# A change to a kernel

A Trainium2 kernel in Tile. Each change is traced through the code before it is run; then its result is given, and at the end why.

## The inputs

The reference program's inputs, by name, type and shape:

~~~text
L0_attn_x: float32 [4, 512, 256]
L0_attn_Wq_down: float32 [256, 48]
L0_attn_q_norm_w: float32 [48]
L0_attn_Wq_up: float32 [48, 2048]
L0_attn_Wq_rope: float32 [256, 1024]
L0_attn_Wkv_down: float32 [256, 64]
L0_attn_kv_norm_w: float32 [64]
L0_attn_Wk_up: float32 [64, 2048]
L0_attn_Wv_up: float32 [64, 2048]
L0_attn_Wk_rope: float32 [256, 1024]
L0_attn_Wout: float32 [2048, 256]
L0_ffn_gate_w: float32 [16, 256]
L0_ffn_W1: float32 [16, 176, 256]
L0_ffn_W2: float32 [16, 256, 176]
L0_ffn_W3: float32 [16, 176, 256]
L0_ffn_Ws1: float32 [352, 256]
L0_ffn_Ws2: float32 [256, 352]
L0_ffn_Ws3: float32 [352, 256]
L0_c: float32 [4, 256]
L0_wmod: float32 [256, 1536]
~~~

## The kernel

This version passes the check below. Parts that the changes do not touch are left out, as marked.

~~~python
from collections import deque
from contextlib import ExitStack
import numpy as np
import concourse.bass as bass
import concourse.tile as tile
from concourse import mybir
from concourse.bass import ts
from concourse.masks import make_identity
from concourse._compat import with_exitstack
F32 = mybir.dt.float32
I32 = mybir.dt.int32
AF = mybir.ActivationFunctionType
ALU = mybir.AluOpType
AX = mybir.AxisListType
PSUM = bass.MemoryType.PSUM
DRAM = bass.MemoryType.DRAM
P = 128
B, S, D = 4, 512, 256
NT = S // P
KD = D // P
H, HD, RD = 16, 128, 64
NPAIR = H // 2
DQ, DKV = 48, 64
E, I = 16, 176
NG, TOPG, TOPK = 4, 2, 4
SH = 2 * I
NB = B * NT
T = B * S
# ... lines 29 to 40 stand in the diff
AHEAD = 3
MW = (3, 7)
THETA = 10000.0
SCALE = (HD + RD) ** -0.5
SWAP = [i ^ 1 for i in range(32)]
@with_exitstack
def adaln_block(ctx: ExitStack, tc: tile.TileContext, a: dict):
    nc = tc.nc
    const = ctx.enter_context(tc.tile_pool(name="const", bufs=1))
    ident = const.tile([P, P], F32, name="ident")
    make_identity(nc, ident)
# ... lines 52 to 63 stand in the diff
    nc.vector.memset(half, -0.5)
    dram = ctx.enter_context(tc.tile_pool(name="dram", bufs=1, space=DRAM))
    xs = dram.tile([XS, ROW], F32, name="xs")
    ys = dram.tile([T * TOPK, D], F32, name="ys")
    modd = dram.tile([B, 4, D], F32, name="modd")
    h2d = dram.tile([B, P, KD, S], F32, name="h2d")
    tabs = [dram.tile([n, 2], I32, name=f"tab{i}") for i, n in enumerate((EARLY, NTILE - EARLY))]
    used = dram.tile([1, E], I32, name="used")
    rdd = dram.tile([B * NPAIR, 2 * NT, P], F32, name="rdd")
    fill = const.tile([P, ROW], F32, name="fill")
    taken = const.tile([P, E], F32, name="taken")
    psum = ctx.enter_context(tc.tile_pool(name="psum", bufs=2, space=PSUM))
    one = ctx.enter_context(tc.tile_pool(name="one", bufs=1))
    mw0 = ctx.enter_context(tc.tile_pool(name="mw0", bufs=MW[0]))
    x_dram = a["x"].rearrange("b (t p) d -> p (b t) d", p=P)
    out_dram = a["out"].rearrange("b (t p) d -> p (b t) d", p=P)
    def rsqrt(out, var, n):
        nc.gpsimd.tensor_tensor(out, var, half[:, 0:n], ALU.pow)
    def norm(pool, b, name, tag, out):
        st = pool.tile([P, NT, 6], F32, tag="st", name=f"st_{name}")
        mv = pool.tile([P, NT, 2], F32, tag="mv", name=f"mv_{name}")
# ... lines 85 to 92 stand in the diff
        rsqrt(rs, ve, NT)
# ... lines 94 to 101 stand in the diff
            )
            if t % 2:
                yield
    routed = {}
    rows = {}
    def spread(b):
        rows[b] = one.tile([P, 3, D], F32, tag="rows", name=f"rows_{b}")
        nc.sync.dma_start(rows[b], modd[b : b + 1, 0:3, :].to_broadcast([P, 3, D]))
    def rank(name, s, n, out):
        r = one.tile([P, NT, n], F32, tag="rk", name=f"rk_{name}")
        out.append(r)
        for t in range(0, NT, 2):
            shape = [P, 2, n, n]
# ... lines 115 to 129 stand in the diff
            yield
    def route(b):
        xn = []
        yield from norm(one, b, f"f{b}", "xn", xn)
        xn = xn[0]
        h2T = one.tile([P, KD, S], F32, tag="h2T", name=f"h2T_{b}")
        engine = nc.gpsimd if b < B - 1 else nc.vector
# ... lines 137 to 153 stand in the diff
                nc.tensor.matmul(
                    pg[:, t, :], h2T[:, k, ts(t, P)], gw[:, k, :],
                    start=(k == 0), stop=(k == KD - 1),
                )
        yield
        s = one.tile([P, NT, E], F32, tag="s", name=f"s_{b}")
# ... lines 160 to 170 stand in the diff
        yield from rank(f"g{b}", gs, NG, gm)
        gm = gm[0]
        nc.vector.tensor_scalar(gm, gm, float(TOPG), None, ALU.is_lt)
        ms = one.tile([P, NT, E], F32, tag="ms", name=f"ms_{b}")
        nc.vector.tensor_tensor(
            ms.rearrange("p t (g e) -> p t g e", g=NG),
            s.rearrange("p t (g e) -> p t g e", g=NG),
            gm.unsqueeze(3).to_broadcast([P, NT, NG, E // NG]), ALU.mult,
        )
        r = []
        yield from rank(f"e{b}", ms, E, r)
# ... lines 182 to 198 stand in the diff
            sv[:, :, 0, :], pp, first.unsqueeze(1).to_broadcast([P, NT, E]), ALU.add
        )
        nc.vector.tensor_tensor(sel, sel, s, ALU.mult)
        tot = one.tile([P, NT], F32, tag="tot", name=f"tot_{b}")
        nc.vector.tensor_reduce(tot, sel, AX.X, ALU.add)
        rt = one.tile([P, NT], F32, tag="rt", name=f"rt_{b}")
        nc.vector.reciprocal(rt, tot)
        nc.vector.tensor_tensor(
            sv[:, :, 1, :], sel, rt.unsqueeze(2).to_broadcast([P, NT, E]), ALU.mult
        )
        yield
        shape = [P, NT, TOPK, E]
        eq = one.tile(shape, F32, tag="eq", name=f"eqk_{b}")
        nc.vector.tensor_tensor(
# ... lines 213 to 228 stand in the diff
                if b < B - 1:
                    h = one.tile([P, 2, ROW], F32, tag="hr", name=f"hr_{b}_{t}_{k2}", bufs=2)
# ... lines 231 to 238 stand in the diff
                        out=xs[:, :],
                        out_offset=bass.IndirectOffsetOnAxis(ap=si[:, t, k2 + k : k2 + k + 1], axis=0),
                        in_=h[:, k, :], in_offset=None, bounds_check=XS - 1, oob_is_err=False,
                    )
                    tc.declare_no_dep(i.ins, group="scatter", reason="each row is written once")
                    tc.add_to_no_dep_group("scatter", i.ins)
                    tc.declare_no_dep(i.ins, group="pad", reason="those rows are no token's")
                    if b == B - 1:
                        tc.add_to_no_dep_group("late", i.ins)
                yield
        if b == B - 2:
            yield from schedule(0)
    def schedule(late):
        n_tiles = NTILE - EARLY if late else EARLY
        pn = psum.tile([P, E], F32, tag="st", bufs=4, name=f"pn_{late}")
        nc.tensor.matmul(pn, ones, run, start=True, stop=True)
        yield
        def small(name, w, dt=F32):
            return one.tile([P, w], dt, tag=f"sch_{name}", name=f"{name}_{late}")
        v = nc.vector
        ni = small("ni", E, I32)
# ... lines 260 to 266 stand in the diff
        v.tensor_copy(n, ni)
        if late:
            v.tensor_tensor(n, n, taken, ALU.subtract)
        m = one.tile([P, E, E], F32, tag="gr", name=f"m_{late}")
        v.tensor_tensor(m, before, n.unsqueeze(1).to_broadcast([P, E, E]), ALU.mult)
        yield
        starts = small("starts", E)
        v.tensor_reduce(starts, m, AX.X, ALU.add)
        ends = small("ends", E)
        v.tensor_tensor(ends, starts, n, ALU.add)
        done = small("done", E + 1)
        v.memset(done[:, 0:1], 1.0)
        v.tensor_scalar(done[:, 1:], ends, number, None, ALU.is_le)
        er = small("er", 2)
        v.tensor_reduce(er[:, 0:1], done[:, 1:], AX.X, ALU.add)
        yield
        its = small("its", E)
        v.tensor_tensor(its, done[:, 0:E], done[:, 1:], ALU.subtract)
        if late:
            v.tensor_tensor(starts, starts, taken, ALU.subtract)
        else:
            v.tensor_scalar(taken, starts, -1.0, float(EARLY), ALU.mult, ALU.add)
            v.tensor_scalar(taken, taken, 0.0, None, ALU.max)
            v.tensor_tensor(taken, taken, n, ALU.min)
        v.tensor_tensor(its, its, starts, ALU.mult)
        past = small("past", 1)
        v.tensor_reduce(past, its, AX.X, ALU.add)
        yield
        v.tensor_tensor(past, number, past, ALU.subtract)
        v.tensor_scalar(past, past, float(P), None, ALU.mult)
        v.scalar_tensor_tensor(er[:, 1:2], er[:, 0:1], float(CAP), past, ALU.mult, ALU.add)
        v.tensor_scalar(er[:, 1:2], er[:, 1:2], float(E * CAP), None, ALU.min)
# ... lines 299 to 314 stand in the diff
            tc.add_to_no_dep_group("late", d.ins)
    order = ExitStack()
    order.enter_context(
        tc.manual_schedule(engines={getattr(mybir.EngineType, e) for e in ("PE", "DVE", "Activation", "SP")})
    )
    with ExitStack() as actx:
        aw = actx.enter_context(tc.tile_pool(name="aw", bufs=1))
        big = actx.enter_context(tc.tile_pool(name="big", bufs=2))
        tmp = actx.enter_context(tc.tile_pool(name="tmp", bufs=2))
        wdown = aw.tile([P, KD, DKV + DQ], F32, name="wdown")
# ... lines 325 to 328 left out
        cq = aw.tile([P, NT, P], F32, name="cq")
        wvo = aw.tile([P, NPAIR, D], F32, name="wvo")
        qn = aw.tile([DQ, 1], F32, name="qn")
        kvn = aw.tile([P, 1], F32, name="kvn")
        cT = aw.tile([P, KD, B], F32, name="cT")
        sc = aw.tile([P, KD, B], F32, name="sc")
        kb = [aw.tile([P, 2, S], F32, name=f"kb{i}") for i in range(2)]
        ckT = aw.tile([P, S], F32, name="ckT")
        wm = a["wmod"].rearrange("(k p) n -> p k n", p=P)
        room = tmp.tile([P, 4, KD, 2 * D], F32, tag="et", name="room", bufs=1)
        wmod = [room[:, i] for i in range(3)]
        wk = room[:, 3].rearrange("p k n -> p (k n)").rearrange("p (h r) -> p h r", r=DKV)
        wq = one.tile([P, H, DQ], F32, tag="h2T", name="wq")
        wv = [one.tile([P, H // 2, DKV], F32, tag="hr", name=f"wv{i}", bufs=2) for i in range(2)]
        wo = tmp.tile([P, H, D], F32, tag="a", name="wo")
        nc.sync.dma_start(cT, a["cT"].rearrange("(k p) b -> p k b", p=P))
        nc.sync.dma_start(x[:, 0:NT, :], x_dram[:, 0:NT, :])
        nc.sync.dma_start(wmod[0], wm[:, :, 0 : 2 * D])
        nc.sync.dma_start(wdown, a["wdown"].rearrange("(k p) n -> p k n", p=P))
        nc.sync.dma_start(kvn, a["kvn"])
# ... lines 349 to 357 left out
        nc.sync.dma_start(wo, a["wo"].rearrange("(h p) d -> p h d", p=P))
        nc.vector.memset(run, 0.0)
        nc.gpsimd.memset(wqk, 0.0)
        nc.gpsimd.memset(cq, 0.0)
        def rest():
            for i in range(2):
                nc.sync.dma_start(wmod[1 + i], wm[:, :, (2 + 2 * i) * D : (4 + 2 * i) * D])
# ... lines 365 to 371 stand in the diff
            pm = psum.tile([P, 4, B], F32, tag="st", bufs=4, name="pm")
            for m in range(4):
                for k in range(KD):
                    nc.tensor.matmul(
                        pm[:, m, :], wmod[0][:, k, ts(m, P)], sc[:, k, :],
                        start=(k == 0), stop=(k == KD - 1),
                    )
            nc.vector.tensor_copy(modT, pm)
            nc.vector.tensor_scalar(modT[:, 2:4, :], modT[:, 2:4, :], 1.0, None, ALU.add)
        def absorb():
            for g in range(2):
                pq = psum.tile([DQ, NPAIR, DKV], F32, tag="st", bufs=4, name=f"pwqk_{g}")
# ... lines 384 to 388 left out
                nc.vector.tensor_scalar(
                    wqk[0:DQ, ts(g, NPAIR // 2), :].rearrange("p j (i r) -> p (j i) r", i=2),
                    pq, qn, SCALE, ALU.mult, ALU.mult,
                )
        def gates():
            for g in range(NPAIR // 2):
                pv = psum.tile([P, 2, D], F32, tag="st", bufs=4, name=f"pwvo_{g}")
# ... lines 396 to 402 left out
                nc.vector.tensor_scalar(wvo[:, ts(g, 2), :], pv, kvn, None, ALU.mult)
            mod = one.tile([B, 4, D], F32, tag="h2T", name="mod")
            for i in range(2):
                pg = psum.tile([B, 2, D], F32, tag="st", bufs=4, name=f"pg_{i}")
# ... lines 407 to 413 left out
            nc.vector.tensor_scalar(mod[:, 2], mod[:, 2], 1.0, None, ALU.add)
            for i in (0, 3):
                yield
                g = mod[:, i]
                sign = tmp.tile([B, D], F32, tag="sign", name=f"sign_{i}", bufs=1)
                nc.vector.tensor_scalar(sign, g, 0.0, 2.0, ALU.is_ge, ALU.mult)
                nc.vector.tensor_scalar(sign, sign, -1.0, None, ALU.add)
                nc.vector.tensor_tensor(g, g, sign, ALU.mult)
                nc.vector.scalar_tensor_tensor(g, g, 0.25, sign, ALU.max, ALU.mult)
            nc.sync.dma_start(modd, mod)
            nc.sync.dma_start(fill, a["fill"])
            nc.sync.dma_start(xs[E * CAP : XS, :], fill)
        st = {}
        def down(b):
            hT = big.tile([P, KD, S], F32, tag="hT", name=f"hT_{b}")
            d = st[b] = dict(hT=hT, qb={}, ctxT={})
# ... lines 430 to 435 stand in the diff
                    nc.tensor.transpose(pt[:, ts(t, P)], xn[:, t, ts(k, P)], ident)
                yield
# ... lines 438 to 444 stand in the diff
                    nc.tensor.matmul(
                        pd[:, t, :], hT[:, k, ts(t, P)], wdown[:, k, :],
                        start=(k == 0), stop=(k == KD - 1),
                    )
            yield
# ... lines 450 to 482 stand in the diff
        def keys(i):
            for s in range(2):
                r = slice(s * 64, s * 64 + 64)
                nc.gpsimd.tensor_copy(kb[i][r, s, :], ckT[r, :])
        def turned(b, j, which):
            d = st[b]
            if which == "q":
                d["qb"][j] = big.tile([P, 2, S], F32, tag="qb", name=f"qb_{b}_{j}")
            w, dst = (wqr, d["qb"][j]) if which == "q" else (wkr, kb[j % 2])
            pp = psum.tile([P, S], F32, tag="proj", name=f"pp{which}_{b}_{j}")
            for k in range(KD):
                nc.tensor.matmul(
                    pp, w[:, k, ts(j, P)], d["hT"][:, k, :], start=(k == 0), stop=(k == KD - 1)
                )
            t0 = tmp.tile([P, S], F32, tag="t0", name=f"t0{which}_{b}_{j}", bufs=1)
            nc.scalar.copy(t0, pp)
            def after():
                t1 = tmp.tile([P, S], F32, tag="t1", name=f"t1{which}_{b}_{j}", bufs=1)
                nc.gpsimd.tensor_tensor(t1, t0, rope[:, 0, :], ALU.mult)
                t2 = tmp.tile([P, S], F32, tag="t2", name=f"t2{which}_{b}_{j}", bufs=1)
                nc.vector.tensor_tensor(t2, pp, rope[:, 1, :], ALU.mult)
                t3 = tmp.tile([P, S], F32, tag="t3", name=f"t3{which}_{b}_{j}")
                nc.vector.stream_shuffle(t3, t2, SWAP)
                nc.gpsimd.tensor_tensor(dst[64:128, 0, :], t1[64:128, :], t3[64:128, :], ALU.add)
                nc.gpsimd.tensor_tensor(dst[0:64, 1, :], t1[0:64, :], t3[0:64, :], ALU.add)
            return after
        def absorbed(b, j):
            d = st[b]
            qb = d["qb"][j]
            pa = psum.tile([P, S], F32, tag="proj", name=f"pa_{b}_{j}")
            nc.tensor.matmul(pa, wqk[:, j, :], d["cqT"], start=True, stop=True)
            nc.scalar.copy(qb[0:64, 0, :], pa[0:64, :])
            nc.scalar.copy(qb[64:128, 1, :], pa[64:128, :])
        def score(b, j, slot):
            s, t = divmod(slot, NT)
            pc = psum.tile([P, S], F32, tag="st", bufs=4, name=f"psc_{b}_{j}_{slot}")
            nc.tensor.matmul(
                pc, st[b]["qb"][j][:, s, ts(t, P)], kb[j % 2][:, s, :], start=True, stop=True
            )
            return pc
        def soft(g, slot, pc):
            nm = tmp.tile([P, 1], F32, tag="nm", name=f"nm_{g}_{slot}", bufs=4)
            nc.vector.tensor_reduce(nm, pc, AX.X, ALU.max, negate=True)
            if slot == 0:
                den[g] = tmp.tile([P, 2 * NT], F32, tag="den", name=f"den_{g}", bufs=2)
                at[g] = tmp.tile([P, NT, 2, NT, NT, 32], F32, tag="a", name=f"a_{g}")
            if g < LASTP:
                e = tmp.tile([P, S], F32, tag="e", name=f"e_{g}_{slot}", bufs=4)
            else:
                e = at[g].rearrange("p l s h t j -> p (l s h t j)")[:, ts(slot, S)]
            nc.scalar.activation(e, pc, AF.Exp, bias=nm, accum_out=den[g][:, slot : slot + 1])
            es[g, slot] = e
            def after():
                s, t = divmod(slot, NT)
                if g == LASTP:
                    rd = tmp.tile([P, 1], F32, tag="rd1", name=f"rd_{g}_{slot}", bufs=4)
                    nc.vector.reciprocal(rd, den[g][:, slot : slot + 1])
                    nc.vector.tensor_scalar(e, e, rd, None, ALU.mult)
                    return
                nc.vector.transpose(
                    at[g][:, :, s, :, t, :].rearrange("p l h j -> p h l j"),
                    e.rearrange("p (h l j) -> p h l j", l=NT, j=32),
                )
                if slot == 2 * NT - 1:
                    move(g)
            return after
        def move(g):
# ... lines 550 to 553 left out
            for q in range(NT):
                for l in range(NT):
                    nc.sync.dma_start(
                        et[g][ts(l, 32), q].rearrange("p s h n -> p (s h n)"),
                        at[g][ts(q, 32), l].rearrange("p s h t j -> p (s h t j)"),
                    )
        def everywhere(g):
            pr = psum.tile([2 * NT, P], F32, tag="st", bufs=4, name=f"prd_{g}")
            nc.tensor.transpose(pr, rds[g], ident)
            rdT = tmp.tile([2 * NT, P], F32, tag="rdT", name=f"rdT_{g}", bufs=1)
            rdb[g] = tmp.tile([P, S], F32, tag="rdb", name=f"rdb_{g}", bufs=1)
            def after():
                nc.scalar.copy(rdT, pr)
                nc.sync.dma_start(rdd[g], rdT)
                for s in range(2):
                    nc.sync.dma_start(
                        rdb[g][ts(s, 64), :],
                        rdd[g, ts(s, NT), :].rearrange("t p -> (t p)").unsqueeze(0).to_broadcast([64, S]),
                    )
            return after
        def flip(g, s, k, vector):
            pt = psum.tile([P, S], F32, tag="st", bufs=4, name=f"ptr_{g}_{s}_{k}")
# ... lines 576 to 583 left out
            else:
                nc.scalar.copy(out, pt)
        def values(g):
            b, j = pairs[g]
            d = st[b]
            cx = psum.tile([P, S], F32, tag="proj", name=f"cx_{g}")
            for k in range(NT):
                for s in range(2):
                    nc.tensor.matmul(
                        cx[s * 64 : s * 64 + 64, :].rearrange("p (q n) -> p q n", q=NT),
                        d["ckv"][:, k, 0, :], et[g][:, :, s, k, :],
                        start=(k == 0), stop=(k == NT - 1),
                    )
            def after():
# ... lines 598 to 602 left out
                else:
                    nc.vector.tensor_tensor(
                        out, v, rdb[g].rearrange("p (t q j) -> p q t j", q=NT, j=32), ALU.mult
                    )
            return after
        def project(g, t):
            b, j = pairs[g]
            d = st[b]
            if (j, t) == (0, 0):
                d["po"] = [
                    psum.tile([P, 2, D], F32, tag=f"po{t2}", bufs=1, name=f"po_{b}_{t2}")
# ... lines 614 to 623 left out
                start=False, stop=(j == NPAIR - 1 and t % 2 == 1),
            )
            if j == NPAIR - 1 and t % 2:
                o = one.tile([P, 2, D], F32, tag=("gr", "eq")[t2], name=f"o_{b}_{t2}")
                nc.vector.tensor_tensor(
                    o, d["po"][t2], rows[b][:, 0, :].unsqueeze(1).to_broadcast([P, 2, D]), ALU.mult
                )
# ... lines 631 to 657 stand in the diff
        turned_k = turned(0, 0, "k")
        for _ in first_down:
            pass
        turned_k()
        keys(0)
        absorbed(0, 0)
        rest()
        steps["route"].append(gates())
        pairs = [(b, j) for b in range(B) for j in range(NPAIR)]
        LASTP = len(pairs) - 1
        den, at, es, et, rds, rdb = {}, {}, {}, {}, {}, {}
        then_do = []
        ahead = None
        for g, (b, j) in enumerate(pairs):
            then = pairs[g + 1] if g < LASTP else None
            for slot in range(2 * NT):
                if (j, slot) == (2 if b == 0 else 0, 0) and b + 1 < B:
                    steps["down"].append(down(b + 1))
                if (j, slot) == (2, 1) and b:
                    steps["route"].append(route(b - 1))
                if (j, slot) == (6, 0):
                    spread(b)
                todo, then_do = then_do, []
                pc = ahead or score(b, j, slot)
                ahead = None
                turn = soft(g, slot, pc)
                for f in todo:
                    f()
                then_do.append(turn)
                if slot == 0 and g > 1:
# ... lines 688 to 695 stand in the diff
                        keys(0)
                if then is not None:
                    if slot == 1:
                        then_do.insert(0, turned(*then, "k"))
                    if slot == 2:
# ... lines 701 to 712 stand in the diff
            f()
        values(LASTP - 1)()
        step_all("route")
        for k in range(NT):
            for s in range(2):
                flip(LASTP, s, k, s == 1)
            project(LASTP - 1, k)
# ... lines 720 to 723 left out
    mt = ctx.enter_context(tc.tile_pool(name="mt", bufs=2))
    found = {}
    def look_up(i):
        late = int(i >= EARLY)
        at = i - EARLY * late
        n = min(AHEAD, (NTILE - EARLY if late else EARLY) - at)
        _, v = nc.values_load_multi_w_load_instructions(
            tabs[late][at : at + n, :].rearrange("i c -> (i c)").unsqueeze(0),
            engines=[mybir.EngineType.SP], min_val=0, max_val=E * CAP,
            skip_runtime_bounds_check_because="both are clamped where they are computed",
        )
        for k in range(n):
            e = nc.s_assert_within(
                v[2 * k], 0, E - 1, skip_runtime_bounds_check_because="clamped where it is computed"
            )
            found[i + k] = e, v[2 * k + 1]
    def load(i):
        late = int(i >= EARLY)
        if i not in found:
            look_up(i)
        e, r = found.pop(i)
        pool = mw0 if i % sum(MW) < MW[0] else mw
        we = pool.tile([P, KD * 2 * I], F32, tag="we", name=f"we_{i}")
        nc.sync.dma_start(we, a["we"][bass.ds(e, 1)].rearrange("o p n -> p (o n)"))
        wl = pool.tile([I2, 2 * D], F32, tag="wl", name=f"wl_{i}")
        nc.sync.dma_start(wl, a["wl"][bass.ds(e, 1)].rearrange("o p n -> p (o n)"))
        xt = pool.tile([P, ROW], F32, tag="xt", name=f"xt_{i}")
        d = nc.sync.dma_start(xt, xs[bass.ds(r, P), :])
        if not late:
            tc.declare_no_dep(d.ins, group="late", reason="the last batch's rows come behind these")
            tc.add_to_no_dep_group("early", d.ins)
        return xt, we, wl
    def turn(xt, i):
        px = psum.tile([P, KD, P], F32, tag="st", bufs=4, name=f"px_{i}")
# ... lines 758 to 762 left out
    def hidden(i, xT, we):
        ph = psum.tile([P, 2 * I], F32, tag="proj", name=f"ph_{i}")
# ... lines 765 to 771 left out
        nc.vector.tensor_tensor(g, g, ph[:, I:], ALU.mult)
        return g
    def back(i, g):
        pg = psum.tile([I2, 2, P], F32, tag="st", bufs=4, name=f"pgT_{i}")
# ... lines 776 to 778 left out
        nc.scalar.copy(gT, pg)
        return gT
    def output(i, gT, xt, we, wl):
        py = psum.tile([P, D], F32, tag=f"po{i % 2}", bufs=1, name=f"py_{i}")
        for f in range(2):
            nc.tensor.matmul(py, gT[:, f, :], wl[:, ts(f, D)], start=(f == 0), stop=(f == 1))
        y = mt.tile([P, D], F32, tag="y", name=f"y_{i}", bufs=12)
        nc.scalar.activation(y, py, AF.Copy, scale=xt[:, D : D + 1])
        s = nc.gpsimd.indirect_dma_start(
            out=ys[:, :],
            out_offset=bass.IndirectOffsetOnAxis(ap=xt[:, D + 1 : D + 2].bitcast(I32), axis=0),
            in_=y, in_offset=None, bounds_check=T * TOPK - 1, oob_is_err=False,
        )
        tc.declare_no_dep(s.ins, group="out", reason="each row is written once")
        tc.add_to_no_dep_group("out", s.ins)
    loaded, turned, g = {}, {}, {}
    ws13 = mt.tile([P, KD, 2 * SH], F32, name="ws13", bufs=1)
    ws2 = mt.tile([P, NFS, D], F32, name="ws2", bufs=1)
    gb = mt.tile([P, B, D], F32, name="gb", bufs=1)
    h2T = []
    late_rows = [mt.tile([P, TOPK, ROW], F32, tag=f"h{t}", name=f"hl_{t}", bufs=1) for t in range(NT)]
    last = route(B - 1)
    for i in range(-2, NTILE):
        if i + 2 < NTILE:
            loaded[i + 2] = load(i + 2)
            turned[i + 2] = turn(loaded[i + 2][0], i + 2)
        if i >= 0:
            gT = back(i, g.pop(i))
        if 0 <= i + 1 < NTILE:
            g[i + 1] = hidden(i + 1, turned.pop(i + 1), loaded[i + 1][1])
        if i >= 0:
# ... lines 810 to 816 stand in the diff
            nc.sync.dma_start(ws13, a["ws13"].rearrange("(k p) n -> p k n", p=P))
            nc.sync.dma_start(
                ws2[:, 0 : NFS - 1, :], a["ws2"][0 : (NFS - 1) * P, :].rearrange("(f p) d -> p f d", p=P)
            )
            nc.sync.dma_start(ws2[0:LASTS, NFS - 1, :], a["ws2"][(NFS - 1) * P : SH, :])
            nc.sync.dma_start(gb, modd[:, 3, :].unsqueeze(0).to_broadcast([P, B, D]))
            for b in range(B):
                h2T.append(mt.tile([P, KD, S], F32, tag=f"h{b}", name=f"h2_{b}", bufs=1))
                nc.sync.dma_start(h2T[b], h2d[b])
    order.close()
    def combine(t):
        yt = mt.tile([P, TOPK, D], F32, tag="yt", name=f"yt_{t}", bufs=4)
        nc.sync.dma_start(
            yt, ys[t * P * TOPK : (t + 1) * P * TOPK, :].rearrange("(p k) d -> p k d", k=TOPK)
        )
        nc.vector.tensor_tensor(yt[:, 0:2, :], yt[:, 0:2, :], yt[:, 2:4, :], ALU.add)
        nc.gpsimd.tensor_tensor(yt[:, 0, :], yt[:, 0, :], yt[:, 1, :], ALU.add)
        nc.vector.tensor_tensor(yt[:, 0, :], yt[:, 0, :], gb[:, t // NT, :], ALU.mult)
        nc.gpsimd.tensor_tensor(x[:, t, :], x[:, t, :], yt[:, 0, :], ALU.add)
    def shared(b):
        gs = []
        for f in range(NFS):
            m = P if f < NFS - 1 else LASTS
            p = [psum.tile([P, S], F32, tag=("st", "proj")[i], bufs=(4, 2)[i], name=f"ps{i}_{b}_{f}") for i in range(2)]
            for i in range(2):
                for k in range(KD):
                    nc.tensor.matmul(
                        p[i][0:m, :], ws13[:, k, i * SH + f * P : i * SH + f * P + m], h2T[b][:, k, :],
                        start=(k == 0), stop=(k == KD - 1),
                    )
            g = mt.tile([P, S], F32, tag="sg", name=f"sg_{b}_{f}", bufs=6)
            nc.scalar.activation(g[0:m, :], p[0][0:m, :], AF.Silu)
            nc.vector.tensor_tensor(g[0:m, :], g[0:m, :], p[1][0:m, :], ALU.mult)
            gs.append(g)
        for t in range(NT):
            pz = psum.tile([P, D], F32, tag="st", bufs=4, name=f"pz_{b}_{t}")
# ... lines 853 to 857 left out
            z = mt.tile([P, D], F32, tag="z", name=f"z_{b}_{t}", bufs=4)
            nc.vector.tensor_tensor(z, pz, gb[:, b, :], ALU.mult)
            nc.vector.tensor_tensor(z, z, x[:, b * NT + t, :], ALU.add)
            nc.sync.dma_start(out_dram[:, b * NT + t, :], z)
    for b in range(B):
# ... lines 863 to 865 left out
def _rope_tables():
    f32 = np.float32
    freqs = f32(1.0) / f32(THETA) ** (np.arange(0, RD, 2, dtype=f32) / f32(RD))
    ang = np.outer(np.arange(S, dtype=f32), freqs.astype(f32)).astype(f32).astype(np.float64)
    cos = np.repeat(np.cos(ang).T, 2, axis=0)
    sin = np.repeat(np.sin(ang).T, 2, axis=0)
    sin[1::2] *= -1.0
    both = np.stack([np.tile(cos, (2, 1)), np.tile(sin, (2, 1))], axis=1)
    return np.ascontiguousarray(both.astype(f32))
def kernel(**inputs):
    import concourse.bacc as bacc
    from concourse.bass_utils import run_bass_kernel_spmd
    v = {k: np.asarray(t) for k, t in inputs.items()}
    def swap_pairs(w):
        return w.reshape(D, NPAIR, 2, RD)[:, :, ::-1].reshape(D, H * RD)
    w13 = np.concatenate([v["L0_ffn_W1"], v["L0_ffn_W3"]], axis=1).transpose(0, 2, 1)
    w2 = v["L0_ffn_W2"].transpose(0, 2, 1)
    fill = np.zeros((P, ROW), np.float32)
    fill[:, D + 1] = np.full(P, NOWHERE, np.int32).view(np.float32)
    token = np.arange(T, dtype=np.int32).reshape(NB, P).T
    arrays = {
# ... lines 887 to 889 left out
        "wdown": np.concatenate([v["L0_attn_Wkv_down"], v["L0_attn_Wq_down"]], axis=1),
        "qn": v["L0_attn_q_norm_w"].reshape(DQ, 1),
        "kvn": np.tile(v["L0_attn_kv_norm_w"], 2).reshape(P, 1),
        "wqr": swap_pairs(v["L0_attn_Wq_rope"]),
        "wkr": swap_pairs(v["L0_attn_Wk_rope"]),
        "wqT": v["L0_attn_Wq_up"].T,
        "wkT": v["L0_attn_Wk_up"].T,
        "wvT": v["L0_attn_Wv_up"].T,
        "wo": v["L0_attn_Wout"],
        "gw": v["L0_ffn_gate_w"].T,
        "ws13": np.concatenate([v["L0_ffn_Ws1"], v["L0_ffn_Ws3"]]).T,
        "ws2": v["L0_ffn_Ws2"].T,
# ... lines 902 to 916 stand in the diff
    nc = bacc.Bacc("TRN2", target_bir_lowering=False, num_devices=1)
    aps = {
        k: nc.dram_tensor(f"in_{k}", t.shape, mybir.dt.from_np(t.dtype), kind="ExternalInput").ap()
        for k, t in arrays.items()
    }
    aps["out"] = nc.dram_tensor("out_x", (B, S, D), F32, kind="ExternalOutput").ap()
    with tile.TileContext(nc) as tc:
# ... lines 924 to 926 left out
~~~

## The check

Each version is built for the chip and then run in the instruction-level simulator with its race detector on. The run must end, and the outputs must be finite and agree with the reference within bounds. A version can fail by a data race, a semaphore race, a deadlock, NaN or inf, wrong values, a read of memory that it has not written, or a refusal by the build. The simulator fills memory that was never written with NaN and refuses most reads of bytes that still belong to an earlier tile. Tile gives a tile its slot at its first write; tiles of one tag take their slots in the order in which the code first writes them, while other ready work may be reordered; a deadlock over slots is found when the kernel is built. The race detector takes semaphore waits and drains, with what follows from them, as order. Queue order serves between TensorE's matmuls and transposes, except in the row-tile case below; on another engine it does not order a compute instruction's write after an earlier compute instruction's read, whatever the distance. It also counts as data races, when nothing orders them, two engines on one PSUM bank and 32-partition quadrant, reads included; two matmuls from different row tiles of one tiling mode into one bank and quadrant; and two Pool instructions in which different Q7 cores both read or both write the same 16 partitions, the cores being counted from each operand's start partition. A wait on an engine's compute instruction covers its earlier compute instructions. Most reads of SBUF or PSUM bytes last written under another tensor's name are refused, padding included.

## Change 1, to the kernel above

~~~diff
--- before.py
+++ after.py
@@ -29,12 +29,15 @@
 I2 = I // 2
 NFS = (SH + P - 1) // P
 LASTS = SH - (NFS - 1) * P
+LAG = 2
 CAP = T + P
 XS = E * CAP + P
 NTILE = (T * TOPK + E * (P - 1)) // P
 EARLY = -((E * (P - 1) - (T - S) * TOPK) // P)
 ROW = D + 2
 NOWHERE = 1 << 20
+BIG = 2.0**60
+TINY = 2.0**-120
 LN_EPS = 1e-5
 RMS_EPS = 1e-6
 ROUTE_STEPS = 2
@@ -52,12 +55,13 @@
     x = const.tile([P, B * NT, D], F32, name="x")
     gw = const.tile([P, KD, E], F32, name="gw")
     before = const.tile([P, E, E], F32, name="before")
+    tie = const.tile([P, E, E], F32, name="tie")
     tri = const.tile([P, P], F32, name="tri")
     ones = const.tile([P, P], F32, name="ones")
     kth = const.tile([P, TOPK, E], F32, name="kth")
     first = const.tile([P, E], F32, name="first")
     number = const.tile([P, 1], F32, name="number")
-    dest = const.tile([P, NB, TOPK], I32, name="dest")
+    dest = const.tile([P, NB, TOPK, 2], I32, name="dest")
     modT = const.tile([P, 4, B], F32, name="modT")
     run = const.tile([P, E], F32, name="run")
     half = const.tile([P, 2 * NT], F32, name="half")
@@ -85,8 +89,7 @@
         for t in range(NT):
             nc.vector.bn_stats(st[:, t, :], x[:, b * NT + t, :])
             nc.vector.bn_aggr(mv[:, t, :], st[:, t, :])
-            if t == 1:
-                yield
+            yield
         ve = pool.tile([P, NT], F32, tag="ve", name=f"ve_{name}")
         nc.vector.tensor_scalar(ve, mv[:, :, 1], LN_EPS, None, ALU.add)
         rs = pool.tile([P, NT], F32, tag="rs", name=f"rs_{name}")
@@ -94,8 +97,9 @@
         nb = pool.tile([P, NT], F32, tag="nb", name=f"nb_{name}")
         xn = pool.tile([P, NT, D], F32, tag=tag, name=f"xn_{name}")
         out.append(xn)
-        yield
+        yield LAG
         nc.vector.scalar_tensor_tensor(nb, mv[:, :, 0], -1.0, rs, ALU.mult, ALU.mult)
+        yield
         for t in range(NT):
             nc.scalar.activation(
                 xn[:, t, :], x[:, b * NT + t, :], AF.Identity, bias=nb[:, t : t + 1], scale=rs[:, t : t + 1]
@@ -115,15 +119,12 @@
             sj = s[:, t : t + 2].unsqueeze(2).to_broadcast(shape)
             si = s[:, t : t + 2].unsqueeze(3).to_broadcast(shape)
             gr = one.tile(shape, F32, tag="gr", name=f"gr_{name}_{t}")
-            eq = one.tile(shape, F32, tag="eq", name=f"eq_{name}_{t}")
-            nc.vector.tensor_tensor(gr, sj, si, ALU.is_gt)
-            nc.vector.tensor_tensor(eq, sj, si, ALU.is_equal)
+            nc.vector.tensor_tensor(gr, sj, si, ALU.subtract)
             if n > NG:
                 yield
             nc.vector.tensor_tensor(
-                eq, eq, before[:, 0:n, 0:n].unsqueeze(1).to_broadcast(shape), ALU.mult
-            )
-            nc.vector.tensor_tensor(gr, gr, eq, ALU.add)
+                gr, gr, tie[:, 0:n, 0:n].unsqueeze(1).to_broadcast(shape), ALU.is_gt
+            )
             if n > NG:
                 yield
             nc.vector.tensor_reduce(r[:, t : t + 2], gr, AX.X, ALU.add)
@@ -137,17 +138,15 @@
         for t in range(NT):
             engine.tensor_tensor(xn[:, t, :], xn[:, t, :], rows[b][:, 2, :], ALU.mult)
             engine.tensor_tensor(xn[:, t, :], xn[:, t, :], rows[b][:, 1, :], ALU.add)
-            if b == B - 1 or t % 2:
-                yield
-        yield
+            yield LAG if t == NT - 1 else 0
         for k in range(KD):
             pt = psum.tile([P, S], F32, tag="st", bufs=4, name=f"pf_{b}_{k}")
             for t in range(NT):
                 nc.tensor.transpose(pt[:, ts(t, P)], xn[:, t, ts(k, P)], ident)
             yield
             nc.scalar.copy(h2T[:, k, :], pt)
-        nc.sync.dma_start(h2d[b], h2T)
-        yield
+            yield LAG * k
+        nc.scalar.dma_start(h2d[b], h2T)
         pg = psum.tile([P, NT, E], F32, tag="st", bufs=4, name=f"pgate_{b}")
         for t in range(NT):
             for k in range(KD):
@@ -160,11 +159,12 @@
         if b < B - 1:
             nc.scalar.activation(s, pg, AF.Exp, scale=-1.0)
             yield
-            nc.vector.tensor_scalar(s, s, 1.0, None, ALU.add)
+            nc.vector.tensor_scalar(s, s, 1.0, 1.0 / BIG, ALU.add, ALU.mult)
             nc.vector.reciprocal(s, s)
         else:
             nc.scalar.activation(s, pg, AF.Sigmoid)
-        yield
+            yield
+            nc.vector.tensor_scalar(s, s, BIG, None, ALU.mult)
         gs = one.tile([P, NT, NG], F32, tag="gs", name=f"gs_{b}")
         nc.vector.tensor_reduce(gs, s.rearrange("p t (g e) -> p t g e", g=NG), AX.X, ALU.max)
         gm = []
@@ -182,17 +182,23 @@
         r = r[0]
         sel = one.tile([P, NT, E], F32, tag="sel", name=f"sel_{b}")
         nc.vector.tensor_scalar(sel, r, float(TOPK), None, ALU.is_lt)
-        upto = one.tile([P, NT + 1, E], F32, tag="upto", name=f"upto_{b}")
-        nc.vector.tensor_copy(upto[:, 0, :], run)
-        for t in range(NT):
-            nc.vector.tensor_tensor(upto[:, t + 1, :], upto[:, t, :], sel[:, t, :], ALU.add)
-        nc.vector.tensor_copy(run, upto[:, NT, :])
+        yield LAG
+        pp = psum.tile([P, NT, E], F32, tag="st", bufs=4, name=f"ppos_{b}")
+        nc.tensor.matmul(pp, tri, sel, start=True, stop=False)
+        nc.tensor.matmul(
+            pp, ones, run.unsqueeze(1).to_broadcast([P, NT, E]), start=False, stop=False
+        )
+        for t in range(NT - 1):
+            nc.tensor.matmul(
+                pp[:, t + 1 :, :], ones, sel[:, t, :].unsqueeze(1).to_broadcast([P, NT - 1 - t, E]),
+                start=False, stop=(t == NT - 2),
+            )
+        yield
+        sums = one.tile([P, E], F32, tag="sums", name=f"sums_{b}")
+        nc.vector.tensor_reduce(sums, sel.rearrange("p t e -> p e t"), AX.X, ALU.add)
+        nc.vector.tensor_tensor(run, run, sums, ALU.add)
         if b == B - 1:
             yield from schedule(1)
-        yield
-        pp = psum.tile([P, NT, E], F32, tag="st", bufs=4, name=f"ppos_{b}")
-        nc.tensor.matmul(pp, tri, sel, start=True, stop=False)
-        nc.tensor.matmul(pp, ones, upto[:, 0:NT, :], start=False, stop=True)
         yield
         sv = one.tile([P, NT, 2, E], F32, tag="sv", name=f"sv_{b}")
         nc.vector.tensor_tensor(
@@ -213,16 +219,20 @@
             eq, r.unsqueeze(2).to_broadcast(shape), kth.unsqueeze(1).to_broadcast(shape),
             ALU.is_equal,
         )
-        sw = one.tile([P, 2, NT, TOPK], F32, tag="sw", name=f"sw_{b}")
+        yield
+        sw = one.tile([P, NT, TOPK], F32, tag="sw", name=f"sw_{b}")
+        to = dest[:, b * NT : (b + 1) * NT]
         for i in range(2):
             m = one.tile(shape, F32, tag="gr", name=f"mk_{b}_{i}")
             nc.vector.tensor_tensor(
                 m, eq, sv[:, :, i, :].unsqueeze(2).to_broadcast(shape), ALU.mult
             )
-            nc.vector.tensor_reduce(sw[:, i], m, AX.X, ALU.add)
+            nc.vector.tensor_reduce(
+                (sw, to[:, :, :, 0].bitcast(F32))[i], m, AX.X, ALU.add
+            )
             yield
         si = one.tile([P, NT, TOPK], I32, tag="si", name=f"si_{b}", bufs=2)
-        nc.vector.tensor_copy(si, sw[:, 0])
+        nc.vector.tensor_copy(si, sw)
         yield
         for t in range(NT):
             for k2 in range(0, TOPK, 2):
@@ -231,8 +241,7 @@
                 else:
                     h = late_rows[t][:, k2 : k2 + 2, :]
                 nc.scalar.copy(h[:, :, 0:D], xn[:, t, :].unsqueeze(1).to_broadcast([P, 2, D]))
-                nc.vector.tensor_copy(h[:, :, D], sw[:, 1, t, k2 : k2 + 2])
-                nc.vector.tensor_copy(h[:, :, D + 1].bitcast(I32), dest[:, b * NT + t, k2 : k2 + 2])
+                nc.vector.tensor_copy(h[:, :, D:].bitcast(I32), to[:, t, k2 : k2 + 2, :])
                 yield "scatter"
                 for k in range(2):
                     i = nc.gpsimd.indirect_dma_start(
@@ -260,7 +269,6 @@
         if late:
             ui = small("ui", E, I32)
             v.tensor_tensor(ui, pn, first, ALU.add)
-            nc.sync.dma_start(used, ui[0:1, :])
         v.tensor_scalar(ni, pn, float(P - 1) if late else 0.0, None, ALU.add)
         v.tensor_scalar(ni, ni, 7, None, ALU.arith_shift_right)
         n = small("n", E)
@@ -299,16 +307,19 @@
         v.tensor_scalar(er[:, 0:1], er[:, 0:1], float(E - 1), None, ALU.min)
         ei = small("ei", 2, I32)
         v.tensor_copy(ei, er)
-        nc.sync.dma_start(tabs[late], ei[0:n_tiles, :])
+        yield LAG
+        nc.scalar.dma_start(tabs[late], ei[0:n_tiles, :])
+        if late:
+            nc.scalar.dma_start(used, ui[0:1, :])
     def pad(g):
         _, v = nc.values_load_multi_w_load_instructions(
             used[:, ts(g, NT)], engines=[mybir.EngineType.SP], min_val=0, max_val=E * CAP,
             skip_runtime_bounds_check_because="at most T tokens choose an expert",
         )
         for i, r in enumerate(v):
-            to = xs[bass.ds(r, P - 1), :]
+            to = xs[bass.ds(r, P), :]
             to = bass.AP(to.tensor, to.offset, to.ap, dep_tracking_offset=(NT * g + i) * CAP * ROW)
-            d = nc.sync.dma_start(to, fill[0 : P - 1, :])
+            d = nc.sync.dma_start(to, fill)
             tc.declare_no_dep(d.ins, group="scatter", reason="these rows are no token's")
             tc.declare_no_dep(d.ins, group="early", reason="early tiles hold tokens alone")
             tc.add_to_no_dep_group("pad", d.ins)
@@ -365,7 +376,7 @@
             for b in range(1, B):
                 nc.sync.dma_start(x[:, ts(b, NT), :], x_dram[:, ts(b, NT), :])
             nc.sync.dma_start(gw, a["gw"].rearrange("(k p) n -> p k n", p=P))
-            for t, n in ((before, "before"), (tri, "tri"), (ones, "ones"), (kth, "kth"), (first, "first"), (number, "number"), (dest, "dest")):
+            for t, n in ((before, "before"), (tie, "tie"), (tri, "tri"), (ones, "ones"), (kth, "kth"), (first, "first"), (number, "number"), (dest, "dest")):
                 nc.sync.dma_start(t, a[n])
         def modulate():
             nc.scalar.activation(sc, cT, AF.Silu)
@@ -430,6 +441,7 @@
             xn = []
             yield from norm(one, b, f"a{b}", "xn", xn)
             xn = xn[0]
+            yield LAG
             for k in range(KD):
                 pt = psum.tile([P, S], F32, tag="st", bufs=4, name=f"pt_{b}_{k}")
                 for t in range(NT):
@@ -438,7 +450,7 @@
                 nc.scalar.activation(
                     hT[:, k, :], pt, AF.Identity, bias=modT[:, k, b : b + 1], scale=modT[:, 2 + k, b : b + 1]
                 )
-            yield
+            yield LAG
             pd = psum.tile([P, NT, DKV + DQ], F32, tag="st", bufs=4, name=f"pd_{b}")
             for t in range(NT):
                 for k in range(KD):
@@ -450,33 +462,37 @@
             cr = one.tile([P, NT, DKV + DQ], F32, tag="cr", name=f"cr_{b}")
             nc.scalar.copy(cr, pd)
             yield
-            sq = one.tile([P, NT, DKV + DQ], F32, tag="sq", name=f"sq_{b}")
+            sq = one.tile([P, NT, DKV + DQ], F32, tag="eq", name=f"sq_{b}")
             nc.vector.tensor_tensor(sq, cr, cr, ALU.mult)
             yield
             ss = one.tile([P, 2, NT], F32, tag="ss", name=f"ss_{b}")
             nc.vector.tensor_reduce(ss[:, 0, :], sq[:, :, 0:DKV], AX.X, ALU.add)
             nc.vector.tensor_reduce(ss[:, 1, :], sq[:, :, DKV:], AX.X, ALU.add)
+            yield
             nc.vector.tensor_scalar(ss[:, 0, :], ss[:, 0, :], 1.0 / DKV, RMS_EPS, ALU.mult, ALU.add)
             nc.vector.tensor_scalar(ss[:, 1, :], ss[:, 1, :], 1.0 / DQ, RMS_EPS, ALU.mult, ALU.add)
             rr = one.tile([P, 2, NT], F32, tag="rr", name=f"rr_{b}")
             rsqrt(rr.rearrange("p c t -> p (c t)"), ss.rearrange("p c t -> p (c t)"), 2 * NT)
-            yield
+            yield LAG
             ckv = d["ckv"] = big.tile([P, NT, 2, DKV], F32, tag="ckv", name=f"ckv_{b}")
-            rk = rr[:, 0, :].unsqueeze(2).to_broadcast([P, NT, DKV])
-            for i in range(2):
-                nc.vector.tensor_tensor(ckv[:, :, i, :], cr[:, :, 0:DKV], rk, ALU.mult)
-            yield
+            shape = [P, NT, 2, DKV]
+            nc.vector.tensor_tensor(
+                ckv, cr[:, :, 0:DKV].unsqueeze(2).to_broadcast(shape),
+                rr[:, 0, :].unsqueeze(2).unsqueeze(3).to_broadcast(shape), ALU.mult,
+            )
+            yield
+            nc.vector.tensor_tensor(
+                cq[:, :, 0:DQ], cr[:, :, DKV:], rr[:, 1, :].unsqueeze(2).to_broadcast([P, NT, DQ]), ALU.mult
+            )
+            yield LAG
             pk = psum.tile([P, S], F32, tag="st", bufs=4, name=f"pk_{b}")
             for t in range(NT):
                 nc.tensor.transpose(pk[:, ts(t, P)], ckv[:, t].rearrange("p i r -> p (i r)"), ident)
-            nc.vector.tensor_tensor(
-                cq[:, :, 0:DQ], cr[:, :, DKV:], rr[:, 1, :].unsqueeze(2).to_broadcast([P, NT, DQ]), ALU.mult
-            )
-            yield
+            yield
+            nc.scalar.activation(ckT, pk, AF.Copy, scale=kvn)
             pc = psum.tile([P, S], F32, tag="st", bufs=4, name=f"pc_{b}")
             for t in range(NT):
                 nc.tensor.transpose(pc[:, ts(t, P)], cq[:, t, :], ident)
-            nc.scalar.activation(ckT, pk, AF.Copy, scale=kvn)
             yield
             cqT = d["cqT"] = big.tile([P, S], F32, tag="cqT", name=f"cqT_{b}")
             nc.scalar.copy(cqT, pc)
@@ -631,27 +647,31 @@
                 xb = x[:, b * NT + 2 * t2 : b * NT + 2 * t2 + 2, :]
                 nc.gpsimd.tensor_tensor(xb, xb, o, ALU.add)
         steps = {"down": deque(), "route": deque()}
-        held = {}
-        def step(kind, free=True):
+        ready = {"down": (0, None), "route": (0, None)}
+        def step(kind, now, free=True):
             q = steps[kind]
             while q:
-                if held.get(kind) and not free:
-                    return
+                at, held = ready[kind]
+                if now < at or held and not free:
+                    return False
                 try:
-                    held[kind] = next(q[0])
-                    return
+                    n = next(q[0])
+                    ready[kind] = (now + 1 + n, None) if isinstance(n, int) else (now + 1, n)
+                    return True
                 except StopIteration:
-                    held[kind] = None
-                    q.popleft()
+                    ready[kind] = now, None
+                    q.popleft(); print("END", kind, now/8)
+            return False
         def step_all(kind):
             while steps[kind]:
-                step(kind)
+                step(kind, 1 << 20)
+                ready[kind] = 0, None
         first_down = down(0)
-        for _ in range(5):
+        for _ in range(10):
             next(first_down)
         modulate()
         nc.gpsimd.tensor_scalar(wqr, wqr, SCALE, None, ALU.mult)
-        for _ in range(4):
+        for _ in range(2):
             next(first_down)
         turned(0, 0, "q")()
         absorb()
@@ -688,8 +708,6 @@
                     ahead = score(b, j, 1)
                     then_do.append(values(g - 2))
                 if slot == 1:
-                    if g:
-                        then_do.append(everywhere(g - 1))
                     if j == 0:
                         keys(1)
                     if j == NPAIR - 1 and then:
@@ -701,12 +719,17 @@
                         then_do.insert(0, turned(*then, "q"))
                     if slot == 3:
                         absorbed(*then)
+                if slot == 3 and g:
+                    then_do.append(everywhere(g - 1))
                 if slot >= NT and g > 1:
                     project(g - 2, slot - NT)
-                if steps["down"]:
-                    step("down")
-                else:
-                    step("route", slot not in (1, 2, 3))
+                now = 2 * NT * g + slot
+                step("down", now)
+                step("route", now, slot not in (1, 2, 3))
+                if g == 0 and slot % 2:
+                    step("route", now + 1)
+                if b == B - 1 and slot == 6:
+                    step("route", now + 1)
             if j == NPAIR - 2:
                 step_all("down")
         for f in then_do:
@@ -810,7 +833,8 @@
             output(i, gT, *loaded.pop(i))
         if i >= 0:
             for _ in range(ROUTE_STEPS):
-                next(last, None)
+                if next(last, None):
+                    break
         if EARLY - 8 <= i < EARLY - 8 + E // NT:
             pad(i - EARLY + 8)
         if i == EARLY + sum(MW):
@@ -902,15 +926,14 @@
         "we": np.concatenate([w13[:, :P], w13[:, P:]], axis=2),
         "wl": np.concatenate([w2[:, :I2], w2[:, I2:]], axis=2),
         "rope": _rope_tables(),
-        "before": np.ascontiguousarray(
-            np.broadcast_to(np.tril(np.ones((E, E), np.float32), -1), (P, E, E))
-        ),
+        "before": np.broadcast_to(np.tril(np.ones((E, E), np.float32), -1), (P, E, E)),
+        "tie": np.broadcast_to(np.tril(np.full((E, E), -TINY, np.float32), -1), (P, E, E)),
         "tri": np.triu(np.ones((P, P), np.float32), 1),
         "ones": np.ones((P, P), np.float32),
         "kth": np.broadcast_to(np.arange(TOPK, dtype=np.float32)[:, None], (P, TOPK, E)),
         "first": np.broadcast_to(np.arange(E, dtype=np.float32) * CAP, (P, E)),
         "number": np.arange(P, dtype=np.float32).reshape(P, 1),
-        "dest": token[:, :, None] * TOPK + np.arange(TOPK, dtype=np.int32),
+        "dest": np.stack([np.zeros((P, NB, TOPK), np.int32), token[:, :, None] * TOPK + np.arange(TOPK, dtype=np.int32)], axis=3),
         "fill": fill,
     }
     arrays = {k: np.ascontiguousarray(t) for k, t in arrays.items()}
~~~

### Trace

1. The diff, hunk by hunk.
- Constants: LAG = 2, BIG, TINY. New const tile `tie`; `dest` becomes [P, NB, TOPK, 2].
- `norm`: a yield after every t, `yield LAG` after `rsqrt`, and a yield after `nb`.
- `rank`: subtract, then `is_gt` against `tie`; the `eq` tile is dropped here.
- `route`: more yields with LAG; `h2d` store moved to the Activation queue; s scaled by 1/BIG or BIG.
- Positions: `pp` built from `run` and `sel` in PSUM tag "st"; `upto` removed, `sums` added.
- `sw` shrinks; weights are reduced into `to[..., 0]` of `dest`; one copy fills h[:, :, D:].
- `schedule`: table stores move to the Activation queue after `yield LAG`. `pad`: P rows.
- `down`: LAG yields, `sq` moves to tag "eq", one `ckv` op, `cq` earlier.
- `step`: a clock `now` with `ready`; "down" and "route" both advance in every slot. `everywhere` moves to slot 3. A print is added.
- Main loop: break after a truthy yield. Host: `tie`, `dest`.

2. `tie`, new read. Written by `nc.sync.dma_start(t, a[n])` from the host entry "tie", which has shape (P, E, E), in `rest()` before any route. gr[i][j] = s_j - s_i compared with 0 above the diagonal and -2^-120 where j < i, so an equal earlier score counts. A difference of exactly 0 exceeds -2^-120, which is the intended tie rule. The slice `tie[:, 0:n, 0:n]` has the shape of the old `before` slice. Closed.

3. `dest`: np.stack over axis 3 of zeros and ids, both (P, NB, TOPK), gives (P, NB, TOPK, 2) int32, matching the tile. `to[:, :, :, 0].bitcast(F32)` is [P, NT, TOPK], the reduce's output shape. Then `h[:, :, D:].bitcast(I32)` is [P, 2, 2] and `to[:, t, k2:k2+2, :]` is [P, 2, 2]. An int32 to int32 VectorE copy of float bits: does it keep them? The Trainium skill says VectorE computes in fp32 with integers exact only below 2^24, and names the bit-vector mode as raw; for a plain same-dtype copy it describes the trick of reinterpreting bf16 data as INT32 as "same bytes". That supports the copy. Closed.

4. `pad`: `xs[bass.ds(r, P), :]` with r = first + count ≤ 15·CAP + T for the last expert; CAP = T + P, so the end is at most 16·CAP = E·CAP, inside XS. `fill` is [P, ROW], written from host data. In bounds.

5. `pp`: matmul with `tri` starts the group over the whole [P, 4·16] output; then `ones`·`run`; then t = 0, 1, 2 add into t+1 onward, with stop at t = 2. This equals the old prefix. `run` is written only after these reads, a dependency seen by Tile. Position bookkeeping holds.

6. In the last batch `pp` stays live through schedule(1), about seven yields, while px, pgT and pn also use "st". Is that a cycle? Slots come from a free pool of four; `pp` takes one and three remain for the others. Nothing printed forces the fifth tile to take the slot of `pp`. No fault is established here.

7. Interleaving of `down` and `route`. Before, `route` moved only when "down" was empty; now both move. Both call `norm(one, b, ..., "xn", xn)`, and pool `one` has bufs=1. The question: can a later `down` write its xn while an earlier `route` still has reads of its own xn to issue? Slots must be counted, 8 per pair and 64 per batch.

8. `route(0)` is appended at b = 1, (j, slot) = (2, 1), slot 17 of that batch. A yield of None or 0 makes the next step now+1; LAG makes it now+3.
- 17 to 20: bn per t. 21: ve, rsqrt, LAG. 24: nb. 25, 26: xn activations.
- 27 to 30: engine multiply and add, LAG at t = 3. 33: transposes k0. 34: copy. 35: transposes k1. 36: copy, LAG·1.
- 39: h2d and pg. 40: Exp. 41, 42: add, reciprocal and the group rank. 43 to 48: expert rank, three steps for each of two t pairs.
- 49: sel, LAG. 52: pp. 53: sums. 54: sv. 55: eq. 56, 57: the two m. 58: si.
- 59: first h copy, which yields "scatter".

9. Scatter phase: eight (t, k2) groups, each a copy step and a scatter step; a held scatter may not run in slots 1, 2, 3 of a pair.
- h copies and scatters: 59/60, 61/62, 63/64.
- The fourth copy is at 65 (slot 1); its scatter is blocked at 66 and 67 and runs at 68.
- Fifth 69/70; sixth 71/72.
- Seventh copy at 73, scatter blocked until 76. Eighth copy at 77, scatter 78.
Each copy is `nc.scalar.copy(h[:, :, 0:D], xn[:, t, :]...)`; the seventh and eighth read xn[:, 3, :] at 73 and 77. The extra step at slot 6 exists only for b == B - 1, and the one at odd slots only for g == 0, so neither speeds up route(0). There is no `step_all("route")` inside the loop.

10. `down(3)` is appended at b = 2, (0, 0), which is slot 64 on the same scale (b + 1 = 3 < 4). Its steps: 64 to 67 bn; 68 ve, rsqrt, LAG; 71 nb; 72 the Identity activations that first write its xn. `step("down", now)` precedes `step("route", now, ...)`, so the write at 72 is emitted before the copies at 73 and 77.

11. Consequence. The new xn needs the only slot of tag "xn" in `one`. That slot is released after all accessors of route(0)'s xn, among them the ScalarE copies emitted at 73 and 77. `tc.manual_schedule` names "Activation", so its instructions stay in emitted order. The activation at 72 waits for a copy behind it in the same queue: a cycle over slots, found at build. A miscount of up to four slots would not remove it, since the last copy is at 77.

12. Could route(0) start earlier, or `gates` delay it? `gates` was queued at the start and can only delay it. `step_all("down")` at j = 6 empties only "down". Neither helps.

13. Other shared tags: `sq` in "eq" is written at slot 20 of a batch, after `o` at 15 and before `eqk` at 55. The tags st, mv and rs of route(0) are done by slot 26, so they do not collide. The cycle is on xn alone.

14. Weighing: values, bounds and PSUM order found no fault. The xn cycle follows from fixed emission order and does not depend on timing, and it is met at build before anything runs. The forecast is a deadlock over the single "xn" slot.

Verdict before the run: it deadlocks (chance of passing: 17 in 100).

### Result

The version deadlocked.

~~~text
DeadlockException: Deadlock detected!
Tile xn_a3_2810 (needed by I-2893, InstActivation from kernel.py::104) is waiting for a slot of tag 'xn' of pool 'one' (bufs=1); all of that tag's slots are held by xn_f0_1866.
Tile pa_2_2_2954 (needed by I-2955, InstMatmult from kernel.py::529) is waiting for a slot of tag 'proj' of pool 'psum' (bufs=2); all of that tag's slots are held by ppk_2_2_2908, ppq_2_2_2934.
If the tiles on a line above must be live at the same time, raise bufs= for their tag or give some of them another tag.
  line 946, in kernel: with tile.TileContext(nc) as tc:
~~~

## Trying a fix

Steps 8 to 11 found it. The message names `xn_a3`, whose activation I-2893 is emitted at 72, and the holder `xn_f0`, still read by copies at 73 and 77. The `pa_2_2` line is the stalled `proj` queue behind it. The repair tried here puts that write after 77.

~~~diff
--- before.py
+++ after.py
@@ -692,5 +692,5 @@
             then = pairs[g + 1] if g < LASTP else None
             for slot in range(2 * NT):
-                if (j, slot) == (2 if b == 0 else 0, 0) and b + 1 < B:
+                if (j, slot) == (2 if b == 0 else 1, 0) and b + 1 < B:
                     steps["down"].append(down(b + 1))
                 if (j, slot) == (2, 1) and b:
~~~

Starting `down` one pair later moves the `xn_a3` write to 80, behind the copy at 77. Its last transposes move to slot 22 of the batch, still before the next `route` writes `xn` at 25; `down` ends near 40, before `step_all`. Its PSUM tiles keep their phase within a pair, and `pc` is read before `pg` is taken at 39. Space is unchanged. The batches after the deadlock, and the int32 copy of weights, are the main risk. Chance of passing: 80 in 100.

The patched version passed the check.

The pass confirms the cause and the pair-long delay for this check; the patched version was not run on a chip. It cures the fault by emitting `xn_a3`'s first write at 80, three slots behind the copy at 77. It gives up an early start of `down(2)` and `down(3)`; batch 1 had no earlier `route` to avoid, so `b == 2` alone should do. A second slot for tag "xn" is another place, its space unproven.

## Why change 1 failed

A tile's slot is free only when every access of the earlier tile is done. An engine named in `tc.manual_schedule` keeps its emitted order, so a first write there cannot wait for a read behind it. Both rules come from Tile, and the message bears them out. Before the change, `if steps["down"]` let `route` move only when `down` was empty. A `route` under way could be overtaken by a `down` there too, so the old code rested on its own step counts as well.

On a chip. The build stops while the instructions are being ordered, so no program exists and nothing reaches a chip.

The trace in hindsight. Steps 8 to 11 decided it, and their counts hold under a recount. Step 11's margin also holds, as 77 less four is 73, still behind 72. The second message line, on "proj", was not foreseen: `turned` runs at once in slots 1 and 2 of the pair, so the two `nc.scalar.copy(t0, pp)` that those slots wait for are emitted at 73 and 74, behind the stalled activation, and `pa_2_2` is asked for at 75. Steps 3 and 6 left doubts: the int32 copy of weight bits was argued from a trick about bf16 data, and `pp` staying live was closed by a slot count. The failing build stopped before anything ran. The patched version ran and passed with both unchanged, so the copy is good enough for the check's bounds, and `pp` brings no deadlock in the patched order.

To carry over. When two generators that took turns are made to advance together, list each bufs=1 tag both write, and compare the emission slot of one's last read with the other's first write. If both instructions sit on the same engine, it is kept in emitted order, and the write comes before that read, while the reader's tile already holds the slot, the build deadlocks. With the two on different engines, follow the waits between them as well, since a cycle can also run over several queues.
